# A change to a kernel

A Trainium2 kernel in raw Bass. Each change is traced through the code before it is run; then its result is given, and at the end why.

## The inputs

From the reference program:

~~~python
kernel_name = 'mk_sandwich_d1_jaxref_r8_809da3'
~~~

The reference program's inputs, by name, type and shape:

~~~text
L0_attn_x: float32 [16, 512, 128]
L0_attn_Wq: float32 [128, 128]
L0_attn_bq: float32 [128]
L0_attn_Wk: float32 [128, 128]
L0_attn_bk: float32 [128]
L0_attn_Wv: float32 [128, 128]
L0_ffn_wqkv: float32 [2, 128, 1536]
L0_ffn_q_scale: float32 [2, 64]
L0_ffn_k_scale: float32 [2, 64]
L0_ffn_wo: float32 [2, 512, 128]
L0_ffn_ln_g: float32 [2, 128]
L0_ffn_ln_b: float32 [2, 128]
L0_ffn_w1: float32 [2, 128, 682]
L0_ffn_b1: float32 [2, 682]
L0_ffn_w2: float32 [2, 341, 128]
L0_ffn_b2: float32 [2, 128]
~~~

## The kernel

This version passes the check below. Parts that the changes do not touch are left out, as marked.

~~~python
from contextlib import ExitStack
from itertools import count
import numpy as np
import concourse.bass as bass
from concourse import mybir
F32 = mybir.dt.float32
BF16 = mybir.dt.bfloat16
F32R = mybir.dt.float32r
I32 = mybir.dt.int32
ALU = mybir.AluOpType
ACT = mybir.ActivationFunctionType
AXX = mybir.AxisListType.X
P = 128
SEQS, SEQ, DIM = 16, 512, 128
TILES = SEQ // P
NT = SEQS * TILES
DEPTH, HEADS, DH, WIN = 2, 8, 64, 64
INNER = HEADS * DH
PAIRS = HEADS // 2
# ... lines 20 to 32 left out
ROOTS_FROM = SEQS
WARM = 10
WAITS = 16
def shape_constants():
# ... lines 37 to 57 left out
    scale = np.power(base[None, :], power[:, None]).astype(np.float32)
    scale = np.concatenate([scale, scale], axis=-1)
# ... lines 60 to 77 left out
class Tile:
    def __init__(self, layer, batch, j):
        self.layer, self.batch, self.slot = layer, batch + j // TILES, j % TILES
        self.n = self.batch * TILES + self.slot
    def back(self, k):
        return Tile(self.layer, self.batch, self.slot - k)
    def there(self):
        return not isinstance(self.n, int) or 0 <= self.n < NT
    def at(self, n):
        return isinstance(self.n, int) and self.n == n
    def done(self, per=1):
        return (self.layer * NT + self.n + 1) * per
    def pair(self):
        return self.layer * (NT // 2) + self.batch * (TILES // 2) + self.slot // 2 + 1
    def x_bank(self):
        return 1 if self.layer and self.at(0) else 2
    def opens_pair(self):
        return self.slot % 2 == 0 and self.there()
# ... lines 96 to 117 left out
class Newton:
    def __init__(self, dve, nc, sem, base, v, half, y, tmp):
        self.dve, self.nc, self.sem, self.base = dve, nc, sem, base
# ... lines 121 to 132 left out
    def times_v(self, k):
        self.dve.wait_ge(self.sem, self.base + 4 + 3 * k)
        self.nc.vector.tensor_tensor(self.tmp, self.tmp, self.half, ALU.mult).then_inc(self.sem, 1)
    def update(self, k):
        self.dve.wait_ge(self.sem, self.base + 5 + 3 * k)
        self.nc.vector.scalar_tensor_tensor(out=self.y, in0=self.tmp, scalar=1.5, in1=self.y,
                                            op0=ALU.add, op1=ALU.mult).then_inc(self.sem, 1)
# ... lines 140 to 146 left out
def build(nc, x, wr, br, wqkv, qks, wo, lgb, w1, b1, w2, ident, shift, decay, ret_cols, ident2, rot, mask, out):
    with ExitStack() as ctx:
        def sb(name, shape, dt=F32):
            return ctx.enter_context(nc.sbuf_tensor(name, shape, dt))
        def sem(name):
            return ctx.enter_context(nc.semaphore(name))
# ... lines 153 to 159 left out
        ret_c = sb("ret_c", [P, 18])
        rot_s = sb("rot_s", [P, TILES, 4, DH])
        mask_b = sb("mask_b", [P, 8 * P], BF16)
        wr_s, wz = sb("wr_s", [P, 3, P]), sb("wz", [P, 2, P])
        br_s, w_sum = sb("br_s", [P, 3]), sb("w_sum", [P, 3])
# ... lines 165 to 177 stand in the diff
        s_r = sb("s_r", [P, SEQ])
        on_s = sb("on_s", [P, TILES, P])
# ... lines 180 to 198 left out
        prob = sb("prob", [P, HEADS, P])
# ... lines 200 to 203 left out
        psum_p, rsum = sb("psum_p", [P, HEADS]), sb("rsum", [P, HEADS])
# ... lines 205 to 221 left out
        xn_r = xn, u[:, 0, :].rearrange("p (t d) -> p t d", t=TILES), u[:, 1, :].rearrange("p (t d) -> p t d", t=TILES)
        xT_r = xnT[:, :], hnT[:, 0:SEQ]
        state = e_tmp[:, :, :].rearrange("p (c a) n -> p c (a n)", c=3)
        z_r, v_r = (rz0[:, :], rz1[:, :]), (rv0[:, :], rv1[:, :])
        ps = ctx.enter_context(nc.psum_tensor("ps", [P, 8, 512], F32))
        consts_in, tables_in, ret_w_in, x_in = sem("consts_in"), sem("tables_in"), sem("ret_w_in"), sem("x_in")
        setup_done, bf16_ready = sem("setup_done"), sem("bf16_ready")
        var_ready, std_ready, rstd_ready, scal_ready = (sem(n) for n in ("var_ready", "std_ready", "rstd_ready", "scal_ready"))
        xn_ready = sem("xn_ready")
        xnT_done, xnT_in = sem("xnT_done"), sem("xnT_in")
# ... lines 232 to 238 stand in the diff
        on_ready, x1_ready = sem("on_ready"), sem("x1_ready")
        stream = sem("stream")
# ... lines 241 to 252 left out
        rsum_ready, pn_ready, oT_in = sem("rsum_ready"), sem("pn_ready"), sem("oT_in")
# ... lines 254 to 258 left out
        hnT_hi, hnT_lo = sem("hnT_hi"), sem("hnT_lo")
        w1_done, gelu_done, u_ready, w2_done = sem("w1_done"), sem("gelu_done"), sem("u_ready"), sem("w2_done")
# ... lines 261 to 267 stand in the diff
        W1_BANK = (2, 4, 7)
        def ret_bank(r):
# ... lines 270 to 275 stand in the diff
        x_v = x.rearrange("(b t p) d -> b p t d", t=TILES, p=P)
        out_v = out.rearrange("(b t p) d -> b p t d", t=TILES, p=P)
        block = ctx.enter_context(nc.Block())
        @block.sync
        def _(sp):
# ... lines 281 to 291 left out
            for l in range(DEPTH):
# ... lines 293 to 296 left out
                def step(t):
                    if t.there():
                        sp.wait_ge(v_in, t.done())
                        nc.sync.dma_start(vb[WIN:P, t.slot], va[0:WIN, t.slot]).then_inc(vb_in[t.slot], 16)
                        if t.slot < TILES - 1:
                            nc.sync.dma_start(vb[0:WIN, t.slot + 1], va[WIN:P, t.slot]).then_inc(vb_in[t.slot + 1], 16)
                        if t.at(2):
                            sp.wait_ge(stream, SEQS * l + 2)
                        fetch(t.back(-2))
                        if t.at(4):
                            sp.wait_ge(stream, SEQS * (l + 1))
# ... lines 308 to 314 left out
        def _(pool):
            for i, (part, value) in enumerate((
                (hT[:, :, 0:1], 0.0),
                (vb[0:WIN, 0], 0.0),
# ... lines 319 to 326 stand in the diff
                (minus_one[:, :], -1.0),
                (ss[:, :, 1:2], 1e-24),
# ... lines 329 to 333 left out
            def split_wqkv(n):
                pool.wait_ge(wqkv_hi, n)
# ... lines 336 to 380 stand in the diff
                else:
                    roots(n)
                    pool.wait_ge(scal_ready, n + 1)
                if n < SEQS:
# ... lines 385 to 413 stand in the diff
                    if on(n, 0):
                        normalise(s, n)
                    if l + 1 == DEPTH:
                        if on(n, 6):
                            r = s - 6
                            pool.wait_ge(e_scaled, r + 1)
                            nc.gpsimd.tensor_tensor(seq_rows(x1, r), seq_rows(x1, r), seq_rows(xf, r), ALU.add).then_inc(e_sum, 1)
                        if on(n, 4):
# ... lines 422 to 424 left out
                            nc.gpsimd.tensor_tensor(e_nm[:, :], mv[:, :, 0], minus_one[:, :], ALU.mult).then_inc(e_var, 1)
# ... lines 426 to 428 left out
                            nc.gpsimd.tensor_tensor(e_rstd[:, :], e_v[:, :], minus_half[:, :], ALU.pow).then_inc(e_root, 1)
                            pool.wait_ge(e_root, r + 1)
                            nc.gpsimd.tensor_tensor(e_nb[:, :], e_nm[:, :], e_rstd[:, :], ALU.mult).then_inc(e_scal, 1)
                def normalise(s, n):
# ... lines 433 to 440 left out
                    if n == 1:
                        pool.wait_ge(w1_hi, l + 1)
                        nc.gpsimd.tensor_tensor(w1_hl[:, 1, :].bitcast(F32R), w1_s[:, :], w1_hl[:, 0, :],
                                                ALU.subtract).then_inc(w1_lo, 1)
# ... lines 445 to 455 left out
        def _(act):
# ... lines 457 to 474 left out
            def split_wqkv(n):
                act.wait_ge(attn_w_in, 16 * N_ATTN_W * n)
                nc.scalar.activation(wqkv_hl[:, 0, :].bitcast(F32R), wqkv_s[:, :], ACT.Copy).then_inc(wqkv_hi, 1)
            def exponentials(t, a):
# ... lines 479 to 481 left out
                for i in range(PAIRS):
                    j = a * PAIRS + i
                    last = nc.scalar.activation(prob[:, j, :], ps[:, 3 + a, i * P:(i + 1) * P], ACT.Exp,
                                                bias=smax[:, j:j + 1], accum_out=psum_p[:, j:j + 1])
# ... lines 486 to 498 left out
            def step(t):
                if t.at(4):
                    if t.layer:
                        act.wait_ge(stream, SEQS * (t.layer + 1))
                    load_ffn(t.layer)
                if t.back(1).there():
                    squares(t.back(1))
                evict(t)
                exponents(t)
            def evict(t):
# ... lines 509 to 511 left out
                if e.there():
# ... lines 513 to 517 left out
                    nc.scalar.activation(kT[:, :, e.slot * P:(e.slot + 1) * P],
                                         ps[:, 6, :].rearrange("p (i n) -> p i n", n=P), ACT.Copy).then_inc(qkT_in, 1)
                if b.there():
# ... lines 521 to 523 left out
                    nc.scalar.activation(va[:, b.slot, :, :], ps[:, 2, :].rearrange("p (h d) -> p h d", d=DH), ACT.Copy).then_inc(v_in, 1)
            def exponents(t):
# ... lines 526 to 528 left out
                if t.opens_pair():
# ... lines 530 to 532 left out
                    nc.scalar.activation(hT[64:P, 0, c + 1:c + 2 * P + 1].bitcast(F32R), ps[64:P, t.x_bank(), 0:2 * P],
                                         ACT.Copy).then_inc(hT_hi, 1)
                if o.there():
# ... lines 536 to 538 left out
                    nc.scalar.activation(oT[:, :], ps[:, 7, :], ACT.Copy).then_inc(oT_in, 1)
                if b.there():
# ... lines 541 to 543 left out
                    nc.scalar.activation(root[:, :, 1:3], ln_v[:, :].unsqueeze(2).to_broadcast([P, 16, 2]), ACT.Exp,
                                         scale=-0.5).then_inc(root_seed, 1)
                if h.there():
                    fetch_pT(h, 1)
# ... lines 548 to 553 stand in the diff
                    if r > 1:
                        act.wait_ge(ret_o_done, r - 1)
                    nc.scalar.activation(z_r[r % 2], ps[:, 3, :], ACT.Copy).then_inc(z_in, 1)
                if 0 <= n - 4 < SEQS:
                    r = n - 4
                    act.wait_ge(scal_ready, n)
                    if r:
# ... lines 561 to 567 stand in the diff
                    act.wait_ge(rv_done, r + 1)
                    nc.scalar.activation(v_r[r % 2], ps[:, 4, :], ACT.Copy, scale=ret_c[:, 0:1]).then_inc(rv_in, 1)
                if 0 <= n - 1 < SEQS:
                    r = n - 1
                    act.wait_ge(xnT_done, r + 1)
# ... lines 573 to 582 stand in the diff
                    nc.scalar.activation(wz[:, :, :], ps[:, 2, 0:2 * P].rearrange("p (a n) -> p a n", a=2), ACT.Copy).then_inc(wz_in, 1)
                if n == 3:
                    split_wqkv(1)
            for n in range(RET_LAST):
                ret(n)
                if n == SEQS - 3:
                    step(Tile(0, 0, 0))
                if n == SEQS - 2:
                    act.wait_ge(bf16_ready, 3)
                    squares(Tile(0, 0, 0))
# ... lines 593 to 609 stand in the diff
                act.wait_ge(ffn_w_in, 16 * N_FFN_W * (l + 1))
                nc.scalar.activation(w1_hl[:, 0, :].bitcast(F32R), w1_s[:, :], ACT.Copy).then_inc(w1_hi, 1)
                act.wait_ge(x_attn, NT * (l + 1))
# ... lines 613 to 615 left out
                def ffn(s, n):
                    g = l * SEQS + s
                    def gelu(c):
# ... lines 619 to 623 left out
                        nc.scalar.activation(gl[c][0:rows, :], ps[0:rows, (W1_BANK[c] + 1) % 8, :], ACT.Gelu,
                                             bias=b1_s[0:rows, 1, c:c + 1]).then_inc(gelu_done, 1)
# ... lines 626 to 629 left out
                    if on(n, 1):
# ... lines 631 to 633 left out
                        for part, dst, src in ((slice(64, P), slice(0, 1), norm0[64:P, bass.ds(s - 1, 1)]),
# ... lines 635 to 638 left out
                            last = nc.scalar.activation(hnT[part, dst], src, ACT.Identity,
                                                        bias=lgb_s[part, 1:2], scale=lgb_s[part, 0:1])
# ... lines 641 to 669 left out
        def _(dve):
            dve.wait_ge(setup_done, SETUPS)
# ... lines 672 to 675 left out
            def spread(src, st_sem, s):
                take_wait()
                for i in range(TILES):
                    nc.vector.bn_stats(stats[:, 0, i, :], src(i)).then_inc(st_sem, 1)
                dve.wait_ge(st_sem, TILES * (s + 1))
                take_wait()
                for i in range(TILES):
                    last = nc.vector.bn_aggr(mv[:, i, :], stats[:, 0, i, :])
                return last
            def moments_of(k, src):
                take_wait()
# ... lines 687 to 710 stand in the diff
                    last = moments_of(0, lambda i: x1[:, n * TILES + i, :])
# ... lines 712 to 715 left out
                if 0 <= n - 3 < SEQS:
                    r = n - 3
# ... lines 718 to 733 stand in the diff
                    dve.wait_ge(std_ready, n + 1)
                    if n > 1:
                        dve.wait_ge(xn_ready, n - 1)
                    if n > 6:
# ... lines 738 to 762 stand in the diff
                nc.vector.tensor_reduce(out=w_sum[:, :], in_=wr_s[:, :, :], axis=AXX, op=ALU.add).then_inc(w_prep, 1)
                dve.wait_ge(w_prep, 1)
                nc.vector.tensor_tensor(w_sum[:, :], br_s[:, :], w_sum[:, :], ALU.subtract).then_inc(w_prep, 1)
                dve.wait_ge(w_prep, 2)
                for a in range(3):
                    last = nc.vector.scalar_tensor_tensor(out=wr_s[:, a, :], in0=w_sum[:, a:a + 1].to_broadcast([P, P]), scalar=1.0 / DIM,
                                                          in1=wr_s[:, a, :], op0=ALU.mult, op1=ALU.add)
# ... lines 770 to 780 left out
            def moments(l, part):
# ... lines 782 to 787 left out
                nc.vector.tensor_tensor(df, st[:, :, :, 1], st[:, :, :, 4], ALU.subtract).then_inc(h_step, 1)
                dve.wait_ge(h_step, own + 1)
                nc.vector.tensor_tensor(df, df, df, ALU.mult).then_inc(h_step, 1)
# ... lines 791 to 793 left out
            def roots(l, part):
                a, b = (q * TILES for q in PARTS[part])
                own = H_STEPS * (2 * l + part)
                total, diff, var, half, y, tmp = (e_tmp[:, i, a:b] for i in range(6))
# ... lines 798 to 822 left out
            def step(t, front=True, rest=True):
# ... lines 824 to 831 left out
                def maxima(a):
                    if e.there():
# ... lines 834 to 836 left out
                        nc.vector.tensor_reduce(out=smax[:, a * PAIRS:(a + 1) * PAIRS],
                                                in_=ps[:, 3 + a, :].rearrange("p (h c) -> p h c", c=P),
                                                axis=AXX, op=ALU.max, negate=True).then_inc(smax_done, 1)
# ... lines 840 to 845 left out
                if front:
# ... lines 847 to 854 left out
                    if b.there():
                        nc.vector.tensor_reduce(out=ss[:, :, 0], in_=sq[:, :].rearrange("p (h d) -> p h d", d=DH),
                                                axis=AXX, op=ALU.add).then_inc(ss_raw, 1)
# ... lines 858 to 875 left out
                if b.there():
                    dve.wait_ge(root_seed, b.done())
                    nc.vector.tensor_reduce(out=step_s[:, :, 0], in_=root[:, :, 1:5], axis=AXX, op=ALU.mult).then_inc(step_t, 1)
                if b.there():
                    dve.wait_ge(step_t, b.done())
                    nc.vector.tensor_reduce(out=root[:, :, 0], in_=step_s[:, :, :], axis=AXX, op=ALU.add).then_inc(step_done, 1)
                if b.there():
# ... lines 883 to 885 left out
                    nc.vector.tensor_reduce(out=rn[:, :], in_=root[:, :, 0:2], axis=AXX, op=ALU.mult).then_inc(rn_ready, 1)
# ... lines 887 to 896 left out
                if o.there():
                    dve.wait_ge(wo_done, o.done())
                    nc.vector.tensor_tensor(xf[:, o.n, :], xf[:, o.n, :], ps[:, 2, 2 * P:3 * P], ALU.add).then_inc(x_attn, 1)
                invert(e, 0)
                if t.at(NT + 1):
                    moments(t.layer, 0)
            for n in range(RET_LAST):
                ret(n)
                if n == 3:
                    dve.wait_ge(tables_in, 16 * N_TABLES)
# ... lines 907 to 923 stand in the diff
                tile_steps(dve, l, BEGUN[l], 5, step)
                moments(l, 1)
                dve.wait_ge(ffn_w_in, 16 * N_FFN_W * (l + 1))
                def ffn(s, n):
                    g = l * SEQS + s
                    if on(n, 1):
                        dve.wait_ge(hnT_hi, g)
                        nc.vector.tensor_tensor(hnT_hl[:, 1, :].bitcast(F32R), hnT[:, 0:SEQ], hnT_hl[:, 0, :],
                                                ALU.subtract).then_inc(hnT_lo, 1)
                    if n == 1:
                        roots(l, 1)
                    if on(n, 2):
                        r = g - 2
                        for c in range(CH):
# ... lines 938 to 941 left out
                            nc.vector.scalar_tensor_tensor(
                                out=u[0:rows, c, :], in0=ps[0:rows, W1_BANK[c], :], scalar=b1_s[0:rows, 0, c:c + 1],
                                in1=gl[c][0:rows, :], op0=ALU.add, op1=ALU.mult).then_inc(u_ready, 1)
# ... lines 945 to 962 left out
        def _(pe):
# ... lines 964 to 966 left out
            mm = nc.tensor.matmul
# ... lines 968 to 989 left out
            def ret(n):
                if 0 <= n - 2 < SEQS:
                    r = n - 2
                    xT = xT_r[r % 2]
                    if n == 2:
                        pe.wait_ge(wz_in, 1)
                    pe.wait_ge(xnT_in, r + 1)
                    if r:
                        pe.wait_ge(z_in, r)
                    mm(ps[:, 3, :], wz[:, 0, :], xT, start=True, stop=True).then_inc(z_done, 1)
                    if r:
                        pe.wait_ge(rv_in, r)
# ... lines 1002 to 1006 left out
                if 0 <= n - 1 < SEQS:
                    r = n - 1
                    pe.wait_ge(xn_ready, r + 1)
                    if r:
                        pe.wait_ge(xnT_in, r)
                    if xn_bank(r) == 6:
                        pe.wait_ge(state_in, r - 1)
                    for i in range(TILES):
                        last = nc.tensor.transpose(ps[:, xn_bank(r), i * P:(i + 1) * P], xn_r[r % 3][:, i, :], id_f[:, :])
                    last.then_inc(xnT_done, 1)
                if 0 <= n - 2 < SEQS:
                    r = n - 2
                    xT, z = xT_r[r % 2], z_r[r % 2]
                    pe.wait_ge(z_in, r + 1)
                    if r:
# ... lines 1022 to 1028 stand in the diff
                if 0 <= n - 2 < SEQS:
                    r = n - 2
# ... lines 1031 to 1041 stand in the diff
                count = kinds * (b - a) * TILES
                slots = slice(0, TILES - 1), slice(1, TILES)
                frm, to = slots if to_next else slots[::-1]
                m = 0 if to_next else 2
                mm(ps[:, MOVE_BANK[part], 0:count], shift_s[:, m, :], src, start=True, stop=False, skip_group_check=True)
                for kind in range(kinds):
                    span = (b - a) * TILES
                    last = mm(ps[:, MOVE_BANK[part], kind * span:(kind + 1) * span].rearrange("p (s t) -> p s t", t=TILES)[:, :, to],
                              shift_s[:, m + 1, :], src[:, kind].rearrange("p (s t) -> p s t", t=TILES)[:, :, frm],
# ... lines 1051 to 1068 left out
            def step(t, front=True, rest=True):
                d, b, h, o = t.back(2), t.back(1), t.back(3), t.back(4)
                if t.at(4) and not t.layer:
                    pe.wait_ge(on_ready, SEQS)
                if front and t.at(1):
                    pe.wait_ge(wqkv_lo, t.layer + 1)
                if t.at(1):
                    pe.wait_ge(wqkv_lo, t.layer + 1)
                    if t.layer == 0:
                        pe.wait_ge(tables_in, 16 * N_TABLES)
                        pe.wait_ge(bf16_ready, 3)
                        pe.wait_ge(on_ready, last_in_0 + 1)
                        pe.wait_ge(xnT_in, SEQS - 2)
                    if t.layer:
                        pe.wait_ge(gelu_done, CH * SEQS * t.layer)
                        pe.wait_ge(u_ready, CH * SEQS * t.layer)
# ... lines 1085 to 1091 left out
                def transpose_p(a):
                    if h.there():
                        if d.there():
                            pe.wait_ge(qkT_in, 2 * d.done() - 1 + a)
                        pe.wait_ge(pn_ready, 2 * h.done() - 1 + a)
                        for i in range(PAIRS):
# ... lines 1098 to 1103 stand in the diff
                        for par, r in enumerate(rows):
                            if d.back(1).there():
                                pe.wait_ge(p_ready, 2 * d.back(1).done() - 1 + par)
                            if d.slot == 0:
                                mm(ps[:, 3 + par, :], id_b[:, :], mask_b[:, 0:512], start=True, stop=False, skip_group_check=True)
                            else:
                                mm(ps[:, 3 + par, :], id2_b[r, :], mask_b[r, 512:1024], start=True, stop=False,
# ... lines 1111 to 1130 left out
                if o.there():
                    pe.wait_ge(pT_in, o.done(2))
                    pe.wait_ge(vb_in[o.slot], (16 if o.slot == 0 else 32) * (o.layer * SEQS + o.batch + 1))
                    if o.back(1).there():
                        pe.wait_ge(oT_in, o.back(1).done())
                    for i in range(HEADS):
                        j, par = i % 2 * PAIRS + i // 2, i % 2
                        for half, values in enumerate((vb, va)):
                            q = slice(half * WIN, (half + 1) * WIN)
                            last = mm(ps[par * DH:(par + 1) * DH, 7, i // 2 * P + q.start:i // 2 * P + q.stop],
                                      values[:, o.slot, i, :], pT[:, j, q], start=True, stop=True)
                    last.then_inc(pv_done, 1)
                if t.at(2):
# ... lines 1144 to 1152 stand in the diff
                        if d.back(2).there():
                            pe.wait_ge(pT_in, 2 * d.back(2).done() - 1 + w)
                        for i in range(PAIRS):
# ... lines 1156 to 1168 left out
                if t.opens_pair():
                    if t.back(1).there():
                        pe.wait_ge(v_in, t.back(1).done())
                    if t.at(0) and t.layer:
                        pe.wait_ge(hnT_in, SEQS * t.layer)
                    pe.wait_ge(xpair_in[t.slot // 2], 16 * (t.layer * SEQS + t.batch + 1))
# ... lines 1175 to 1179 left out
                if o.there():
# ... lines 1181 to 1187 left out
                    for i in range(PAIRS):
                        last = mm(ps[:, 2, 2 * P:3 * P], oT[:, i * P:(i + 1) * P], wo_s[:, i, :], start=(i == 0), stop=(i == PAIRS - 1))
                    last.then_inc(wo_done, 1)
            prepare()
            for n in range(RET_LAST):
# ... lines 1193 to 1207 stand in the diff
                    g = l * SEQS + s
                    def w1_product(c):
# ... lines 1210 to 1286 left out
~~~

## The check

Each version is built for the chip and then run in the instruction-level simulator with its race detector on. The run must end, and the outputs must be finite and agree with the reference within bounds. A version can fail by a data race, a semaphore race, a deadlock, NaN or inf, wrong values, a read of memory that it has not written, or a refusal by the build. The simulator fills memory that was never written with NaN and refuses most reads of bytes that still belong to an earlier tile.

## Change 1, to the kernel above

~~~diff
--- before.py
+++ after.py
@@ -165,13 +165,14 @@
         eps_s = sb("eps_s", [P, 1])
         stats = sb("stats", [P, 3, TILES, 6])
         e_tmp = sb("e_tmp", [P, 6, NT])
-        minus_half8, r_sum2 = sb("minus_half8", [P, 2 * TILES]), sb("r_sum2", [P, 2, 2 * TILES])
+        minus_half8 = sb("minus_half8", [P, 2 * TILES])
         eps_t, minus_half, minus_one = (sb(n, [P, TILES]) for n in ("eps_t", "minus_half", "minus_one"))
         e_v, e_nm, e_rstd, e_nb = (sb(n, [P, TILES]) for n in ("e_v", "e_nm", "e_rstd", "e_nb"))
         mv = sb("mv", [P, TILES, 2])
-        r_sum = sb("r_sum", [P, 3 * TILES, 2])
-        r_diff = sb("r_diff", [P, 3, TILES])
-        var, std, rstd, nbias = (sb(n, [P, 2, 3, TILES]) for n in ("var", "std", "rstd", "nbias"))
+        r_st = sb("r_st", [P, 2, 3 * TILES, 5])
+        r_diff = sb("r_diff", [P, 3 * TILES])
+        r_nb = sb("r_nb", [P, 2, 3 * TILES, 2])
+        var, std, nbias = (sb(n, [P, 2, 3 * TILES]) for n in ("var", "std", "nbias"))
         xn = sb("xn", [P, TILES, P])
         xnT = sb("xnT", [P, SEQ])
         rz0, rz1, rv0, rv1 = (sb(n, [P, SEQ]) for n in ("rz0", "rz1", "rv0", "rv1"))
@@ -232,7 +233,7 @@
         w_prep, wz_done, wz_in = sem("w_prep"), sem("wz_done"), sem("wz_in")
         z_done, rv_done, z_in, rv_in = sem("z_done"), sem("rv_done"), sem("z_in"), sem("rv_in")
         ret_s_done, decayed, ret_o_done = sem("ret_s_done"), sem("decayed"), sem("ret_o_done")
-        ret_w_done, state_step, state_in = sem("ret_w_done"), sem("state_step"), sem("state_in")
+        ret_w_done, state_first, state_step, state_in = (sem(n) for n in ("ret_w_done", "state_first", "state_step", "state_in"))
         x_st, o_st = sem("x_st"), sem("o_st")
         sum_ready, diff_ready, sq_ready, nb_step = sem("sum_ready"), sem("diff_ready"), sem("sq_ready"), sem("nb_step")
         r_scaled, r_eps, r_root, r_nm = sem("r_scaled"), sem("r_eps"), sem("r_root"), sem("r_nm")
@@ -261,7 +262,7 @@
         e_st, e_mv, e_var, e_root, e_scal, e_scaled, e_sum, stored = (sem(n) for n in (
             "e_st", "e_mv", "e_var", "e_root", "e_scal", "e_scaled", "e_sum", "stored"))
         N_CONSTS, N_TABLES, N_RET_W, N_ATTN_W, N_FFN_W = 3, 3, 3, 3, 4
-        SETUPS = 14
+        SETUPS = 17
         H_STEPS = 5
         PARTS = ((0, SEQS - 1), (SEQS - 1, SEQS))
         MOVE_BANK = (0, 6)
@@ -270,6 +271,12 @@
             return 7 if r % 2 or r > SEQS - 6 else 0
         def xn_bank(r):
             return 1 if r < SEQS - 2 else 6
+        def score_bank(r):
+            return 5 if r < SEQS - 1 else 3
+        def state_bank(r):
+            return 6 if r < SEQS - 1 else 4
+        def kinds(n):
+            return slice(0 if n < SEQS else TILES, TILES if n < 3 else 3 * TILES)
         last_in_0 = max(r for r in range(SEQS) if ret_bank(r) == 0)
         def seq_rows(t, s):
             return t[:, bass.ds(s * TILES, TILES), :]
@@ -319,8 +326,11 @@
                 (u[96:P, CH - 1, :], 1.0),
                 (eps_s[:, :], EPS),
                 (stats[:, :, :, :], 0.0),
-                (r_sum[:, :, :], 0.0),
-                (var[:, :, :, :], 1.0),
+                (r_st[:, :, :, 1:5], 0.0),
+                (r_st[:, :, :, 0:1], -0.5),
+                (r_nb[:, :, 0:TILES, 1:2], 1.0),
+                (r_nb[:, :, TILES:3 * TILES, 1:2], 0.0),
+                (var[:, :, :], 1.0),
                 (eps_t[:, :], EPS),
                 (minus_half[:, :], -0.5),
                 (minus_half8[:, :], -0.5),
@@ -336,45 +346,51 @@
                 nc.gpsimd.tensor_tensor(wqkv_hl[:, 1, :].bitcast(F32R), wqkv_s[:, :], wqkv_hl[:, 0, :],
                                         ALU.subtract).then_inc(wqkv_lo, 1)
             def step(t):
-                b, e = t.back(1), t.back(2)
+                sums(t.back(1))
+                scale(t.back(1))
+                for a in range(2):
+                    normalise_p(t.back(2), a)
+            def sums(b):
                 if b.there():
                     pool.wait_ge(rotated, b.done())
                     if b.back(1).there():
                         pool.wait_ge(qkT_done, b.back(1).done(2))
                     nc.gpsimd.tensor_tensor(qk_sum[:, :, :], qk_c[:, :, :], qk_s[:, :, :], ALU.add).then_inc(summed, 1)
+            def scale(b):
+                if b.there():
                     pool.wait_ge(summed, b.done())
                     pool.wait_ge(rn_ready, b.done())
                     for w in range(2):
                         part = qk_sum[:, w, :].rearrange("p (h d) -> p h d", d=DH)
                         nc.gpsimd.tensor_tensor(part, part, rn[:, w * HEADS:(w + 1) * HEADS].unsqueeze(2).to_broadcast(
                             [P, HEADS, DH]), ALU.mult).then_inc(qk_ready, 1)
+            def normalise_p(e, a):
                 if e.there():
-                    for a in range(2):
-                        pool.wait_ge(rsum_ready, 2 * e.done() - 1 + a)
-                        part = prob[:, a * PAIRS:(a + 1) * PAIRS, :]
-                        nc.gpsimd.tensor_tensor(part, part, rsum[:, a * PAIRS:(a + 1) * PAIRS].unsqueeze(2).to_broadcast(
-                            [P, PAIRS, P]), ALU.mult).then_inc(pn_ready, 1)
+                    pool.wait_ge(rsum_ready, 2 * e.done() - 1 + a)
+                    part = prob[:, a * PAIRS:(a + 1) * PAIRS, :]
+                    nc.gpsimd.tensor_tensor(part, part, rsum[:, a * PAIRS:(a + 1) * PAIRS].unsqueeze(2).to_broadcast(
+                        [P, PAIRS, P]), ALU.mult).then_inc(pn_ready, 1)
             def affine(dst, src, n, k):
                 for i in range(TILES):
-                    last = nc.gpsimd.tensor_scalar(dst[:, i, :], src[:, i, :], rstd[:, n % 2, k, i:i + 1],
-                                                   nbias[:, n % 2, k, i:i + 1], ALU.mult, ALU.add)
+                    j = k * TILES + i
+                    last = nc.gpsimd.tensor_scalar(dst[:, i, :], src[:, i, :], r_st[:, n % 2, j, 1:2],
+                                                   nbias[:, n % 2, j:j + 1], ALU.mult, ALU.add)
                 return last
             def roots(n):
                 k = n - ROOTS_FROM + 1
-                v, r, b = (t[:, n % 2, 1:3, :] for t in (var, rstd, nbias))
+                j = slice(TILES, 3 * TILES)
+                v, b, mean2, r = var[:, n % 2, j], nbias[:, n % 2, j], r_st[:, n % 2, j, 2], r_st[:, n % 2, j, 1]
                 pool.wait_ge(var_ready, n + 1)
-                pool.wait_ge(nb_step, n + 1)
-                nc.gpsimd.tensor_tensor(v, v, ret_c[:, 10:18].rearrange("p (a t) -> p a t", a=2), ALU.mult).then_inc(r_scaled, 1)
+                nc.gpsimd.tensor_tensor(v, v, ret_c[:, 10:18], ALU.mult).then_inc(r_scaled, 1)
                 pool.wait_ge(r_scaled, k)
-                nc.gpsimd.tensor_tensor(v, v, ret_c[:, 2:10].rearrange("p (a t) -> p a t", a=2), ALU.add).then_inc(r_eps, 1)
+                nc.gpsimd.tensor_tensor(v, v, ret_c[:, 2:10], ALU.add).then_inc(r_eps, 1)
                 pool.wait_ge(r_eps, k)
-                if n - 3 >= 0:
-                    pool.wait_ge(on_ready, min(n - 4, SEQS))
-                nc.gpsimd.tensor_tensor(r, v, minus_half8[:, :].rearrange("p (a t) -> p a t", a=2), ALU.pow).then_inc(r_root, 1)
+                pool.wait_ge(on_ready, min(n - 4, SEQS))
+                nc.gpsimd.tensor_tensor(r, v, minus_half8[:, :], ALU.pow).then_inc(r_root, 1)
                 pool.wait_ge(r_root, k)
-                nc.gpsimd.tensor_tensor(b, r_sum2[:, n % 2, :].rearrange("p (a t) -> p a t", a=2), r, ALU.mult).then_inc(r_nm, 1)
+                nc.gpsimd.tensor_tensor(b, mean2, r, ALU.mult).then_inc(r_nm, 1)
                 pool.wait_ge(r_nm, k)
-                nc.gpsimd.tensor_tensor(b, b, minus_half8[:, :].rearrange("p (a t) -> p a t", a=2), ALU.mult).then_inc(scal_ready, 1)
+                nc.gpsimd.tensor_tensor(b, b, minus_half8[:, :], ALU.mult).then_inc(scal_ready, 1)
             def ret(n):
                 if n < ROOTS_FROM:
                     pool.wait_ge(scal_ready, n + 1)
@@ -385,29 +401,54 @@
                     if n > 2:
                         pool.wait_ge(ret_w_done, n - 2)
                     affine(xn_r[n % 3], x1[:, n * TILES:(n + 1) * TILES, :], n, 0).then_inc(xn_ready, 1)
+                if n < ROOTS_FROM:
+                    last_norm(n)
+                    add(n)
+                if n == 2:
+                    masks()
+                if n == 3:
+                    split_wqkv(1)
+            def last_norm(n):
                 if 0 <= n - 5:
                     r = n - 5
                     affine(xf[:, r * TILES:(r + 1) * TILES, :], x1[:, r * TILES:(r + 1) * TILES, :], n, 1).then_inc(stream, 1)
+            def add(n):
                 if 0 <= n - 3 < SEQS:
                     r = n - 3
                     rows = x1[:, r * TILES:(r + 1) * TILES, :]
                     pool.wait_ge(on_ready, r + 1)
                     nc.gpsimd.tensor_tensor(rows, rows, on_s[:, :, :], ALU.add).then_inc(x1_ready, 1)
-                if n == 2:
-                    masks()
-                if n == 3:
-                    split_wqkv(1)
             def masks():
                 pool.wait_ge(tables_in, 16 * N_TABLES)
                 nc.gpsimd.tensor_copy(id_b[:, :], id_f[:, :]).then_inc(bf16_ready, 1)
                 nc.gpsimd.tensor_copy(id2_b[:, :], id2_f[:, :]).then_inc(bf16_ready, 1)
                 nc.gpsimd.tensor_copy(mask_b[:, :], mask_f).then_inc(bf16_ready, 1)
             for n in range(RET_LAST):
-                ret(n)
-                if n == SEQS - 1:
-                    step(Tile(0, 0, 1))
-                if SEQS < n <= SEQS + 3:
-                    step(Tile(0, 0, n - SEQS + 1))
+                if n == SEQS:
+                    sums(Tile(0, 0, 0))
+                    ret(n)
+                    scale(Tile(0, 0, 0))
+                    last_norm(n)
+                    add(n)
+                elif n == SEQS + 2:
+                    sums(Tile(0, 0, 1))
+                    add(n - 1)
+                    scale(Tile(0, 0, 1))
+                    normalise_p(Tile(0, 0, 0), 0)
+                    ret(n)
+                    normalise_p(Tile(0, 0, 0), 1)
+                    last_norm(n)
+                    sums(Tile(0, 0, 2))
+                    add(n)
+                    scale(Tile(0, 0, 2))
+                    normalise_p(Tile(0, 0, 1), 0)
+                    normalise_p(Tile(0, 0, 1), 1)
+                else:
+                    ret(n)
+                    if n > SEQS:
+                        last_norm(n)
+                if n == SEQS + 3:
+                    step(Tile(0, 0, 4))
             for l in range(DEPTH):
                 tile_steps(pool, l, BEGUN[l], 3, step)
                 def ffn(s, n):
@@ -548,6 +589,12 @@
                 if e.there():
                     exponentials(e, 0)
             def ret(n):
+                if 0 <= n - 3 < SEQS:
+                    r = n - 3
+                    act.wait_ge(ret_w_done, r + 1)
+                    if r:
+                        act.wait_ge(ret_o_done, r)
+                    nc.scalar.activation(state[:, 0, :], ps[:, state_bank(r), 0:P], ACT.Copy).then_inc(state_first, 1)
                 if 0 <= n - 2 < SEQS:
                     r = n - 2
                     act.wait_ge(z_done, r + 1)
@@ -561,7 +608,8 @@
                         act.wait_ge(x1_ready, r)
                     for i in range(TILES):
                         last = nc.scalar.activation(on_s[:, i, :], ps[:, ret_bank(r), i * P:(i + 1) * P], ACT.Identity,
-                                                    bias=nbias[:, (n - 1) % 2, 2, i:i + 1], scale=rstd[:, (n - 1) % 2, 2, i:i + 1])
+                                                    bias=nbias[:, (n - 1) % 2, 2 * TILES + i:2 * TILES + i + 1],
+                                                    scale=r_st[:, (n - 1) % 2, 2 * TILES + i, 1:2])
                     last.then_inc(on_ready, 1)
                 if 0 <= n - 2 < SEQS:
                     r = n - 2
@@ -573,10 +621,16 @@
                     if r > 1:
                         act.wait_ge(ret_s_done, r - 1)
                     nc.scalar.activation(xT_r[r % 2], ps[:, xn_bank(r), :], ACT.Copy).then_inc(xnT_in, 1)
+                j = kinds(n)
+                act.wait_ge(diff_ready, n + 1)
+                if n > 1:
+                    act.wait_ge(var_ready, n - 1)
+                nc.scalar.activation(r_st[:, n % 2, j, 4], r_diff[:, j], ACT.Square, scale=(DIM / 4.0) ** 0.5).then_inc(sq_ready, 1)
                 if n < ROOTS_FROM:
                     act.wait_ge(var_ready, n + 1)
-                    nc.scalar.activation(std[:, n % 2, 0:2, :], var[:, n % 2, 0:2, :], ACT.Sqrt, bias=eps_s[:, 0:1], scale=1.0 / DIM)
-                    nc.scalar.activation(std[:, n % 2, 2, :], var[:, n % 2, 2, :], ACT.Sqrt, bias=ret_c[:, 1:2],
+                    nc.scalar.activation(std[:, n % 2, 0:2 * TILES], var[:, n % 2, 0:2 * TILES], ACT.Sqrt, bias=eps_s[:, 0:1],
+                                         scale=1.0 / DIM)
+                    nc.scalar.activation(std[:, n % 2, 2 * TILES:], var[:, n % 2, 2 * TILES:], ACT.Sqrt, bias=ret_c[:, 1:2],
                                          scale=1.0 / DIM).then_inc(std_ready, 1)
                 if n == 0:
                     act.wait_ge(wz_done, 1)
@@ -593,17 +647,17 @@
                     evict(Tile(0, 0, 1))
                 if n == SEQS - 1:
                     nc.scalar.preload_act_table_set("natural_log_exp_and_others")
+                if n == SEQS:
                     exponents(Tile(0, 0, 1))
-                if n == SEQS:
+                if n == SEQS + 1:
                     squares(Tile(0, 0, 1))
-                if n == SEQS + 1:
                     evict(Tile(0, 0, 2))
+                if n == SEQS + 2:
                     exponents(Tile(0, 0, 2))
                     squares(Tile(0, 0, 2))
-                if n == SEQS + 2:
                     evict(Tile(0, 0, 3))
+                if n == SEQS + 3:
                     exponents(Tile(0, 0, 3))
-                if n == SEQS + 3:
                     step(Tile(0, 0, 4))
             for l in range(DEPTH):
                 tile_steps(act, l, BEGUN[l], 4, step)
@@ -687,24 +741,21 @@
                 for i in range(TILES):
                     last = nc.vector.bn_stats(stats[:, k, i, :], src(i))
                 return last
-            def fold(n, a, b):
-                halves = stats[:, a:b, :, :].rearrange("p k t (h c) -> p (k t) c h", h=2)
-                k, t = slice(a * TILES, b * TILES), slice(a, b)
+            def fold(n):
+                halves = stats[:, :, :, :].rearrange("p k t (h c) -> p (k t) c h", h=2)
+                j, m = kinds(n), n % 2
                 dve.wait_ge(x_st, n + 1)
                 if n:
-                    dve.wait_ge(nb_step, n)
-                nc.vector.tensor_reduce(out=r_sum[:, k, :], in_=halves[:, :, 1:3, :], axis=AXX, op=ALU.add).then_inc(sum_ready, 1)
-                nc.vector.tensor_tensor(r_diff[:, t, :], stats[:, t, :, 1], stats[:, t, :, 4], ALU.subtract).then_inc(diff_ready, 1)
-                dve.wait_ge(diff_ready, n + 1)
-                nc.vector.scalar_tensor_tensor(out=r_diff[:, t, :], in0=r_diff[:, t, :], scalar=DIM / 4.0, in1=r_diff[:, t, :],
-                                               op0=ALU.mult, op1=ALU.mult).then_inc(sq_ready, 1)
+                    dve.wait_ge(sq_ready, n)
+                nc.vector.tensor_reduce(out=r_diff[:, j], in_=halves[:, j, 1, :], axis=AXX, op=ALU.subtract).then_inc(diff_ready, 1)
+                if n > 1:
+                    dve.wait_ge(scal_ready, n - 1)
+                nc.vector.tensor_reduce(out=r_st[:, m, j, 2:4], in_=halves[:, j, 1:3, :], axis=AXX, op=ALU.add).then_inc(sum_ready, 1)
+            def variance(n):
+                j, m = kinds(n), n % 2
                 dve.wait_ge(sum_ready, n + 1)
                 dve.wait_ge(sq_ready, n + 1)
-                if n > 1:
-                    dve.wait_ge(scal_ready, n - 1)
-                last = nc.vector.tensor_tensor(var[:, n % 2, t, :], r_sum[:, k, 1].rearrange("p (k t) -> p k t", t=TILES),
-                                               r_diff[:, t, :], ALU.add)
-                last.then_inc(var_ready, 1)
+                nc.vector.tensor_reduce(out=var[:, m, j], in_=r_st[:, m, j, 3:5], axis=AXX, op=ALU.add).then_inc(var_ready, 1)
             def ret(n):
                 if n < SEQS:
                     dve.wait_ge(x_in, 16 * (n + 1))
@@ -718,16 +769,17 @@
                     dve.wait_ge(ret_o_done, r + 1)
                     last = moments_of(2, lambda i: ps[:, ret_bank(r), i * P:(i + 1) * P])
                 last.then_inc(x_st, 1)
-                fold(n, 0 if n < SEQS else 1, 1 if n < 3 else 3)
+                fold(n)
                 if n == 0:
                     prepare()
+                variance(n)
                 if 0 <= n - 2 < SEQS:
                     r = n - 2
                     if n == 2:
                         dve.wait_ge(consts_in, 16 * N_CONSTS)
                     dve.wait_ge(ret_s_done, r + 1)
                     nc.vector.tensor_tensor(s_r[:, :].rearrange("p (t i) -> p t i", t=TILES),
-                                            ps[:, 5, :].rearrange("p (t i) -> p t i", t=TILES),
+                                            ps[:, score_bank(r), :].rearrange("p (t i) -> p t i", t=TILES),
                                             decay_s[:, :].unsqueeze(1).to_broadcast([P, TILES, P]), ALU.mult).then_inc(decayed, 1)
                 if n < ROOTS_FROM:
                     m = n % 2
@@ -738,25 +790,20 @@
                         dve.wait_ge(stream, n - 6)
                     if n > 4:
                         dve.wait_ge(on_ready, n - 4)
-                    nc.vector.reciprocal(rstd[:, m, :, :], std[:, m, :, :]).then_inc(rstd_ready, 1)
+                    nc.vector.reciprocal(r_st[:, m, :, 1], std[:, m, :]).then_inc(rstd_ready, 1)
                     dve.wait_ge(rstd_ready, n + 1)
-                    nc.vector.scalar_tensor_tensor(out=nbias[:, m, :, :], in0=r_sum[:, :, 0].rearrange("p (k t) -> p k t", t=TILES),
-                                                   scalar=-0.5, in1=rstd[:, m, :, :], op0=ALU.mult, op1=ALU.mult).then_inc(nb_step, 1)
+                    nc.vector.tensor_reduce(out=r_nb[:, m, :, 0], in_=r_st[:, m, :, 0:3], axis=AXX, op=ALU.mult).then_inc(nb_step, 1)
                     dve.wait_ge(nb_step, n + 1)
-                    nc.vector.tensor_scalar(nbias[:, m, 0, :], nbias[:, m, 0, :], 1.0, None, ALU.add).then_inc(scal_ready, 1)
-                else:
-                    dve.wait_ge(sum_ready, n + 1)
-                    if n > ROOTS_FROM + 1:
-                        dve.wait_ge(scal_ready, n - 1)
-                    nc.vector.tensor_copy(r_sum2[:, n % 2, :], r_sum[:, TILES:3 * TILES, 0]).then_inc(nb_step, 1)
+                    nc.vector.tensor_reduce(out=nbias[:, m, :], in_=r_nb[:, m, :, :], axis=AXX, op=ALU.add).then_inc(scal_ready, 1)
                 if 0 <= n - 2 < SEQS:
                     r = n - 2
-                    dve.wait_ge(ret_w_done, r + 1)
-                    nc.vector.tensor_copy(state[:, 0, :], ps[:, 6, 0:P]).then_inc(state_step, 1)
                     for c in (1, 2):
-                        dve.wait_ge(state_step, 2 * r + c)
+                        if c == 1:
+                            dve.wait_ge(state_first, r + 1)
+                        else:
+                            dve.wait_ge(state_step, r + 1)
                         nc.vector.scalar_tensor_tensor(out=state[:, c, :], in0=state[:, c - 1, :], scalar=GAMMA ** float(P),
-                                                       in1=ps[:, 6, c * P:(c + 1) * P], op0=ALU.mult,
+                                                       in1=ps[:, state_bank(r), c * P:(c + 1) * P], op0=ALU.mult,
                                                        op1=ALU.add).then_inc(state_step if c == 1 else state_in, 1)
             def prepare():
                 dve.wait_ge(ret_w_in, 16 * N_RET_W)
@@ -907,17 +954,14 @@
                     rotation(0)
                 if n == SEQS - 3:
                     step(Tile(0, 0, 0))
-                if n == SEQS - 2:
+                if n == SEQS - 1:
                     step(Tile(0, 0, 1), rest=False)
-                if n == SEQS - 1:
+                if n == SEQS:
                     step(Tile(0, 0, 1), front=False)
-                if n == SEQS:
-                    step(Tile(0, 0, 2), rest=False)
                 if n == SEQS + 1:
-                    step(Tile(0, 0, 2), front=False)
-                    step(Tile(0, 0, 3), rest=False)
+                    step(Tile(0, 0, 2))
                 if n == SEQS + 2:
-                    step(Tile(0, 0, 3), front=False)
+                    step(Tile(0, 0, 3))
                 if n == SEQS + 3:
                     step(Tile(0, 0, 4))
             for l in range(DEPTH):
@@ -1022,7 +1066,7 @@
                         pe.wait_ge(decayed, r)
                     for i in range(TILES):
                         c = slice(i * P, (i + 1) * P)
-                        last = mm(ps[:, 5, c], xT[:, c], z[:, c], start=True, stop=True)
+                        last = mm(ps[:, score_bank(r), c], xT[:, c], z[:, c], start=True, stop=True)
                     last.then_inc(ret_s_done, 1)
                 if n >= SEQS - 1:
                     outputs(n)
@@ -1031,11 +1075,11 @@
                     if 0 <= n - 1 < SEQS and xn_bank(n - 1) == 6:
                         pe.wait_ge(xnT_in, n)
                     pe.wait_ge(rv_in, r + 1)
-                    if r:
+                    if r and state_bank(r) == 6:
                         pe.wait_ge(state_in, r)
                     for i in range(TILES - 1):
                         c = slice(i * P, (i + 1) * P)
-                        last = mm(ps[:, 6, c], xn_r[r % 3][:, i, :], v_r[r % 2][:, c], start=True, stop=True)
+                        last = mm(ps[:, state_bank(r), c], xn_r[r % 3][:, i, :], v_r[r % 2][:, c], start=True, stop=True)
                     last.then_inc(ret_w_done, 1)
             def shifted(part, src, kinds, to_next):
                 a, b = PARTS[part]
@@ -1098,6 +1142,9 @@
                             last = nc.tensor.transpose(ps[:, 5 + a, i * P:(i + 1) * P], prob[:, a * PAIRS + i, :], id_f[:, :])
                         last.then_inc(pT_done, 1)
                 def scores():
+                    if t.at(2) and not t.layer:
+                        pe.wait_ge(decayed, SEQS)
+                        pe.wait_ge(state_in, SEQS)
                     if d.there():
                         pe.wait_ge(qkT_in, d.done(2))
                         rows = [slice(par * DH, (par + 1) * DH) for par in range(2)]
@@ -1144,9 +1191,9 @@
                     if t.layer:
                         pe.wait_ge(stream, SEQS * (t.layer + 1))
                     else:
-                        pe.wait_ge(decayed, SEQS)
-                        pe.wait_ge(state_in, SEQS)
-                        pe.wait_ge(rv_in, SEQS)
+                        pe.wait_ge(decayed, SEQS - 1)
+                        pe.wait_ge(state_in, SEQS - 1)
+                        pe.wait_ge(xnT_in, SEQS)
                 if d.there():
                     for w in range(2):
                         pe.wait_ge(qk_ready, 2 * d.done() - 1 + w)
@@ -1193,15 +1240,8 @@
                 ret(n)
                 if n in (SEQS - 3, SEQS - 2):
                     step(Tile(0, 0, n - SEQS + 3))
-                if n == SEQS:
-                    step(Tile(0, 0, 2), rest=False)
-                if n == SEQS + 1:
-                    step(Tile(0, 0, 2), front=False)
-                    step(Tile(0, 0, 3), rest=False)
-                if n == SEQS + 2:
-                    step(Tile(0, 0, 3), front=False)
-                if n == SEQS + 3:
-                    step(Tile(0, 0, 4))
+                if n > SEQS and n - SEQS < 4:
+                    step(Tile(0, 0, n - SEQS + 1))
             for l in range(DEPTH):
                 tile_steps(pe, l, BEGUN[l], 4, step)
                 def ffn(s, n):
~~~

### Trace

1. The hunks, in order.
- SBUF: `r_sum`, `r_sum2` and `rstd` go. `r_st` [P,2,12,5] and `r_nb` [P,2,12,2] come. `r_diff`, `var`, `std` and `nbias` are flattened.
- Semaphores: `state_first` is added, and `SETUPS` goes 14 to 17.
- Helpers `score_bank`, `state_bank` and `kinds` are added. Round 15 uses banks 3 and 4 instead of 5 and 6.
- Pool memsets: `r_st` columns 0 and 1:5, `r_nb` in two parts, `var`.
- Pool: `step` is split into `sums`, `scale` and `normalise_p`. `affine` and `roots` are re-indexed. `last_norm` and `add` are split out, and the loop from n = 16 is reordered.
- ACT: the copy of `state[:, 0]`, the on_s operands, a new Square with a `diff_ready` wait, the Sqrt slices, and the calls moved to later n.
- DVE: `fold` and `variance`, the reciprocal and bias through `tensor_reduce`, the state steps, and the step calls moved.
- PE: the score and state banks, waits moved into `scores`, and step calls at n = 17 to 19.

2. Setup count. The old list has `r_sum` and `var`, two entries. The new list has `r_st` twice, `r_nb` twice and `var`, five entries. Two become five, and 14 becomes 17. The disjoint slices cover columns 0 to 4 of `r_st` and column 1 of `r_nb`. Column 0 of `r_nb` is written by the `nb_step` reduce before it is read. This closes.

3. Arithmetic. `halves[:, j, 1, :]` holds stats 1 and 4, and the reduce subtracts them; the sign vanishes in the square. Square with scale (128/4)^0.5 gives 32·diff², the old value. `variance` adds columns 3 and 4, that is, the summed M2 and the square. The bias reduce multiplies -0.5, rstd and the mean sum. The second reduce adds 1 for kind 0 and 0 for the others, as the old code did. For n < 3 `kinds` limits the statistics to j = 0:4; the other j of `r_st` columns 2:5 and of `var` hold memset values, with `var` at 1. The values agree.

4. Reuse of `r_st`. Does DVE overwrite columns 2 and 3 of a slot too early? `dve.wait_ge(scal_ready, n - 1)` stands before that write, and iteration n-2's scalars follow its variance. Column 4: ACT waits for `var_ready` n-1, so variance n-2 has read it. Column 1: the old waits on `xn_ready`, `stream` and `on_ready` remain on DVE, and in `roots` there is `on_ready` min(n-4, 16). `r_diff`: DVE waits for `sq_ready` n. These close.

5. State chain. ACT waits for `ret_w_done` r+1 and `ret_o_done` r, then writes `state[:, 0]`. DVE c = 1 waits for `state_first` r+1, and c = 2 for `state_step` r+1, now one increment a round. ACT reads bank 6 before DVE does, so those two never meet there. For r = 15, bank 4 is written after `pe.wait_ge(rv_in, r + 1)` = 16, and bank 3 after `z_in` 16, so the earlier readers are finished. Tile 0's scores into banks 3 and 4 wait for `decayed` 16 and `state_in` 16. This closes as to data.

6. ACT now waits for DVE in every `ret(n)`. The lines `j = kinds(n)` and `act.wait_ge(diff_ready, n + 1)` stand outside any condition. The only increment is in DVE `fold(n)`, once per `ret(n)`. Before the change ACT waited for iteration n's statistics only for n < 16, through `var_ready`. From n = 16 on, ACT `ret(n)` therefore cannot finish until DVE has reached `ret(n)`. The steps interleaved between the rets must respect that.

7. n = 16. DVE: `ret(16)`, then the rest of step(1), which waits for `root_seed` 1. ACT: `ret(16)` waits for `diff_ready` 17, given inside DVE `ret(16)`, before that rest. ACT then runs `exponents(Tile(0, 0, 1))`, which gives `root_seed` 1. DVE goes on, `rn_ready` 1 follows, and Pool `scale(Tile(0, 0, 0))` runs. No cycle here.

8. n = 17. DVE: `ret(17)`, which ends by waiting for `state_first` 16, then the full `step(Tile(0, 0, 2))`. ACT: `ret(17)`, then `squares(Tile(0, 0, 1))` and `evict(Tile(0, 0, 2))`, and no exponents. `state_first` 16 comes at the head of ACT `ret(18)`, with r = 15. If PE produces tile 1's v only after `scores`, ACT's evict would already be stuck; the lines that give this order are left out. Taking the favourable order, ACT passes evict, gives `state_first` 16, and DVE enters step(2).

9. What does DVE step(2) need? With b = tile 1, `dve.wait_ge(root_seed, b.done())` needs (0 + 1 + 1) = 2. ACT increments `root_seed` once per call of `exponents` whose b exists. The definition of b there and in the DVE step is left out, but PE prints b as `t.back(1)`, and ACT's `step` does `squares(t.back(1))` before `exponents(t)`. As a cross-check, `step(Tile(0, 0, 0))` runs at n = 13, before `squares(Tile(0, 0, 0))` at n = 14, so it cannot have seeded tile 0. After `exponents(Tile(0, 0, 1))` the count is therefore 1.

10. Where does the second increment come from? `if n == SEQS + 2:` now guards `exponents(Tile(0, 0, 2))`, so it follows ACT `ret(18)`. Inside `ret(18)`, ACT waits for `diff_ready` 19. That count comes from `fold(18)` in DVE `ret(18)`, which follows step(2) in DVE's program. So DVE waits in step(2) for `root_seed` 2. ACT waits in `ret(18)` for `diff_ready` 19. Each increment lies behind the other engine's wait.

11. Can anything break the cycle? `diff_ready` has no other printed increment. RET_LAST exceeds 19, since the loops name n == SEQS + 3, so `ret(18)` does run. `front=False` and `rest=False` do not apply: step(2) is called whole, so its root part executes. The old schedule had DVE's rest of step(2) and ACT's exponents(2) both at n = 17; the new one separates them by one iteration. Tile 3 has the same shape: DVE step(3) at 18, ACT exponents(3) after `ret(19)`. The cycle follows from program order and counts alone, so timing does not matter.

12. Pool, briefly. At n = 18 `scale(Tile(0, 0, 1))` waits for `rn_ready` 2, which step(2) never reaches, so Pool stops too. PE stops at a later wait. Its `add` order is sound: r = 13 at 16, then r = 14 and r = 15 within 18.

13. Weighing. Setup, arithmetic, buffer reuse and bank moves close. The cycle between DVE `root_seed` 2 and ACT `diff_ready` 19 is certain on every schedule and comes before any output of the attention layers. The order of v against scores in step 8 could only stop the run a little earlier, in the same way. The forecast is a deadlock.

Verdict before the run: it deadlocks (chance of passing: 5 in 100).

### Result

The version deadlocked.

~~~text
DeadlockException: Deadlock detected!
simulate(): machine quiescent with 15 timeline(s) still parked — deadlock:
  Core 0: DVE waits for ACT, ACT waits for DVE.
  The program has branches, so an instruction said to be still to come may never run.
  Core 0: DVE is stuck at I-3604 (TensorTensor, kernel.py:919): hT_hi (Sem148) is 1 and must be >= 2. ACT I-1530 (Activation, kernel.py:574) would add 1, but comes 3 instructions after I-1526
~~~

## Trying a fix

Steps 10 and 11 found the cycle. The message meets it earlier: DVE's `step(Tile(0, 0, 2))` needs `hT_hi` 2 and finds 1, while ACT's I-1530 in `exponents(Tile(0, 0, 2))` stands behind I-1526, likely the Square awaiting `diff_ready` 19. Tile 3 repeats it one round later.

~~~diff
--- before.py
+++ after.py
@@ -589,4 +589,10 @@
                 if e.there():
                     exponentials(e, 0)
+            def square_diff(n):
+                j = kinds(n)
+                act.wait_ge(diff_ready, n + 1)
+                if n > 1:
+                    act.wait_ge(var_ready, n - 1)
+                nc.scalar.activation(r_st[:, n % 2, j, 4], r_diff[:, j], ACT.Square, scale=(DIM / 4.0) ** 0.5).then_inc(sq_ready, 1)
             def ret(n):
                 if 0 <= n - 3 < SEQS:
@@ -622,9 +628,6 @@
                         act.wait_ge(ret_s_done, r - 1)
                     nc.scalar.activation(xT_r[r % 2], ps[:, xn_bank(r), :], ACT.Copy).then_inc(xnT_in, 1)
-                j = kinds(n)
-                act.wait_ge(diff_ready, n + 1)
-                if n > 1:
-                    act.wait_ge(var_ready, n - 1)
-                nc.scalar.activation(r_st[:, n % 2, j, 4], r_diff[:, j], ACT.Square, scale=(DIM / 4.0) ** 0.5).then_inc(sq_ready, 1)
+                if n not in (SEQS + 2, SEQS + 3):
+                    square_diff(n)
                 if n < ROOTS_FROM:
                     act.wait_ge(var_ready, n + 1)
@@ -655,8 +658,10 @@
                 if n == SEQS + 2:
                     exponents(Tile(0, 0, 2))
+                    square_diff(n)
                     squares(Tile(0, 0, 2))
                     evict(Tile(0, 0, 3))
                 if n == SEQS + 3:
                     exponents(Tile(0, 0, 3))
+                    square_diff(n)
                     step(Tile(0, 0, 4))
             for l in range(DEPTH):
~~~

At n = 18 and 19 ACT still gives `state_first` 16 and `on_ready` first, then runs `exponents`, and only then waits for `diff_ready`. DVE can finish `step(2)` and `step(3)` before `fold(18)` and `fold(19)`. Counts and waits of the Square stay the same. The risk is a left-out wait in `exponents` or `evict`, or a fault in the reordered Pool calls that the deadlock hid. The printed waits show no further cycle, so a pass is more likely than not. Chance of passing: 74 in 100.

The patched version passed the check.

The run confirms that the cycle is gone; the patched version was not run on a chip. It is a cure: `square_diff` keeps its waits and count. DVE's `variance(18)` and `variance(19)` now wait behind ACT's `exponents` for tiles 2 and 3. No run tested the n = 19 move alone. "Tile 3 repeats it" holds for `root_seed` 3; tile 3 opens no pair. Reading I-1526 as the Square, and expecting that no left-out wait in `exponents` or `evict` would close another cycle, rested on lines that are left out; the patch moved only the Square with its waits, and it passed.

## Why change 1 failed

The rule comes from the code: an engine runs its program in order, so an increment placed behind an unmet wait cannot serve the engine that must satisfy that wait. Before the change, ACT's `ret(n)` for n of 16 or more did not wait for DVE's statistics of round n, and `exponents(Tile(0, 0, 2))` stood at n = 17. The Trainium skill's hang page lists unsatisfiable semaphore waits as a cause, so a chip would hang too (not run).

The trace in hindsight. Steps 6 and 8 decided it, with the ACT half of step 10.

Step 10, "DVE waits in step(2) for `root_seed` 2", and step 13, which puts the cycle at "DVE `root_seed` 2", name the wrong semaphore: the run shows DVE at the `hT_hi` wait. Both increments lie in the same ACT call, so the cycle is the same.

Step 8 took a favourable order past `evict` because lines were left out. The result bears it out: DVE had reached `step(Tile(0, 0, 2))`, which follows its wait for `state_first` 16, and ACT gives that count at the head of `ret(18)`. Step 9 inferred b from neighbouring code, and step 11 inferred RET_LAST.

To carry over. When an engine's loop body gains a wait on another engine's result, list the calls interleaved between rounds on both engines, and check that no increment which the other engine needs before it gives that result stands behind the new wait.
